# A change to a kernel

A Trainium2 kernel in raw Bass. Each change is traced through the code before it is run; then its result is given, and at the end why.

## The inputs

From the reference program:

~~~python
kernel_name = 'mk_flamingo_gated_d2_seqx_r8_33f818'
~~~

The reference program's inputs, by name, type and shape:

~~~text
x: float32 [64, 64, 128]
ctx_1024: float32 [64, 64, 128]
g_xattn: float32 [2]
g_ffn: float32 [2]
L0_xattn_Wg: float32 [128, 8]
L0_xattn_bg: float32 [8]
L0_xattn_W1: float32 [8, 128, 512]
L0_xattn_b1: float32 [8, 512]
L0_xattn_W2: float32 [8, 512, 128]
L0_xattn_b2: float32 [8, 128]
L0_ffn_gate_w: float32 [32, 128]
L0_ffn_gate_bias: float32 [32]
L0_ffn_w_gate: float32 [32, 64, 128]
L0_ffn_w_up: float32 [32, 64, 128]
L0_ffn_w_down: float32 [32, 128, 64]
L0_ffn_sh_gate: float32 [128, 128]
L0_ffn_sh_up: float32 [128, 128]
L0_ffn_sh_down: float32 [128, 128]
L1_xattn_W_Q: float32 [128, 128]
L1_xattn_b_Q: float32 [128]
L1_xattn_W_K: float32 [128, 128]
L1_xattn_b_K: float32 [128]
L1_xattn_W_V: float32 [128, 128]
L1_xattn_b_V: float32 [128]
L1_xattn_W_O: float32 [128, 128]
L1_xattn_b_O: float32 [128]
L1_ffn_W1: float32 [512, 128]
L1_ffn_b1: float32 [512]
L1_ffn_W2: float32 [128, 512]
L1_ffn_b2: float32 [128]
~~~

## The kernel

This version passes the check below. Parts that the changes do not touch are left out, as marked.

~~~python
from contextlib import ExitStack
import concourse.bass as bass
from concourse import mybir
F32 = mybir.dt.float32
F16 = mybir.dt.float16
I32 = mybir.dt.int32
U32 = mybir.dt.uint32
ALU = mybir.AluOpType
ACT = mybir.ActivationFunctionType
AX = mybir.AxisListType
P = 128
CT = 512
JT = CT // P
WSCALE = 64.0
EPS = 1e-5
SEQ = 64
HEADS, DK = 16, 8
# ... lines 18 to 22 left out
        self.eng, self.sem, self.n = eng, sem, 0
# ... lines 24 to 34 left out
def at_least(eng, sem, count):
    if isinstance(count, int) and count <= 0:
        return
    eng.wait_ge(sem, count)
# ... lines 39 to 49 left out
        self.hi = sb(name + "_hi", [P, depth, CT], F16)
        self.lo = sb(name + "_lo", [P, depth, CT], F16)
# ... lines 52 to 56 left out
        self.hi_ready = sem(name + "_hi_ready")
        self.lo_ready = sem(name + "_lo_ready")
def build_flamingo(nc, x_d, ctxT_d, g_xattn_d, g_ffn_d, wg_d, bg_d, w1_d, b1_d, w2_d, b2_d,
                   gate_w_d, gate_bias_d, w_gate_d, w_up_d, w_down_d, sh_gate_d, sh_up_d, sh_down_d,
                   wq_d, bq_d, wk_d, bk_d, wv_d, bv_d, wo_d, bo_d, f1_d, fb1_d, f2_d, fb2_d, out_d):
    T = x_d.shape[0]
    NT, NC = T // P, T // CT
# ... lines 64 to 70 left out
    NB = CT // SEQ
    BP = NB // 2
# ... lines 73 to 76 left out
    with ExitStack() as ctx:
        def sb(name, shape, dt):
            return ctx.enter_context(nc.sbuf_tensor(name, shape, dt))
        def sem(name):
            return ctx.enter_context(nc.semaphore(name))
        x_sb = sb("x_sb", [P, NT, P], F32)
        w1 = sb("w1", [P, 2, E8 * FC * P], F16)
        w2 = sb("w2", [P, 2, E8 * FC * P], F16)
# ... lines 85 to 101 left out
        bk_col = sb("bk_col", [P, 1], F32)
        bv_bc = sb("bv_bc", [P, P], F32)
        bv8 = sb("bv8", [P, NB * SEQ], F32)
# ... lines 105 to 111 left out
        ones16 = sb("ones16", [P, CT], F16)
        ident16 = sb("ident16", [P, P], F16)
# ... lines 114 to 121 stand in the diff
        tern_nhs = sb("tern_nhs", [P, 2], F32)
        staged = [sem("staged0"), sem("staged1")]
        split_hi_done = sem("split_hi_done")
        split_lo_done = sem("split_lo_done")
        small_loaded = sem("small_loaded")
        tern_loaded = sem("tern_loaded")
        const_ready = sem("const_ready")
# ... lines 129 to 131 left out
        tanh_ready = sem("tanh_ready")
        dve_chain = sem("dve_chain")
# ... lines 134 to 141 stand in the diff
        a_hh = halves[:, 0, 0:2 * FC * ROWS].rearrange("p (b k t) -> p b k t", b=2, k=FC)
        a_hl = halves[:, 0, 2 * FC * ROWS:].rearrange("p (b k t) -> p b k t", b=2, k=FC)
        a_yg = stage[:, 1, 0:TOP * CT].rearrange("p (k j d) -> p k j d", k=TOP, d=P)
        a_rows = sb("a_rows", [P, 4, 2, 2 * P], F16)
        a_xT = sb("a_xT", [P, 2, 2, ROWS], F16)
# ... lines 147 to 173 left out
        vbd_ready = sem("vbd_ready")
# ... lines 175 to 239 left out
        b_x_done = sem("b_x_done")
        c_q = sb("c_q", [P, CT], F32)
# ... lines 242 to 248 stand in the diff
        c_max = sb("c_max", [P, 2, HEADS], F32)
        w1_f32 = w1[:, :, :].bitcast(F32)
# ... lines 251 to 253 left out
        a_r4 = a_r[:, :, :, :].rearrange("p b (k m) t -> p (b k) (m t)", m=2)
        c_on = a_r4[:, 0, :].rearrange("p (j h k) -> p j h k", h=HEADS, k=DK)
        c_oh, c_ol = tern_neg[:, 0, 0:CT // 2].bitcast(F16), tern_neg[:, 0, CT // 2:].bitcast(F16)
        c_y = a_r4[:, 1, :].rearrange("p (j d) -> p j d", d=P)
        c_qp_ready = sem("c_qp_ready")
        c_q_ready = sem("c_q_ready")
        c_ql_ready = sem("c_ql_ready")
# ... lines 261 to 267 stand in the diff
        c_s_ready = sem("c_s_ready")
        c_shift_ready = sem("c_shift_ready")
# ... lines 270 to 272 left out
        c_o_ready = sem("c_o_ready")
# ... lines 274 to 280 left out
        d_g = w2[:, 0, :].bitcast(F32).rearrange("p (k t) -> p k t", k=FC)
        d_gh = w2[:, 1, 0:FC * CT].rearrange("p (k t) -> p k t", k=FC)
# ... lines 283 to 288 stand in the diff
        d_gl_ready = sem("d_gl_ready")
        d_y_ready = sem("d_y_ready")
# ... lines 291 to 322 left out
        a_ve = sb("a_ve", [P, NT], F32)
        a_rstd = sb("a_rstd", [P, NT], F32)
# ... lines 325 to 330 stand in the diff
        ps2 = ctx.enter_context(nc.psum_tensor("ps2", [P, 2, 512], F32))
        ps_out = ctx.enter_context(nc.psum_tensor("ps_out", [P, 512], F32))
# ... lines 333 to 338 left out
        A_JOBS = [(cols(w1, 0, H), w1_d[:, 0:H]), (cols(w1, H, H), w1_d[:, H:2 * H]),
                  (cols(w2, 0, H), w2_d[:, 0:H]), (cols(w2, H, H), w2_d[:, H:2 * H])]
        NA = len(A_JOBS)
        B_JOBS = [
# ... lines 343 to 348 left out
        NBJ = len(B_JOBS)
        SMALL = [
            (b1T[:, :], b1_d), (b2_bc[:, :], b2_d.partition_broadcast(P)),
            (bq_col[:, :], bq_d), (bk_col[:, :], bk_d), (fb1_col[:, :], fb1_d),
            (gates[:, 0:2], g_xattn_d.partition_broadcast(P)), (gates[:, 2:4], g_ffn_d.partition_broadcast(P)),
            (gbias_bc[:, :], gate_bias_d.partition_broadcast(P)), (bv_bc[:, :], bv_d.partition_broadcast(P)),
            (bo_bc[:, :], bo_d.partition_broadcast(P)), (fb2_bc[:, :], fb2_d.partition_broadcast(P)),
# ... lines 356 to 383 stand in the diff
        def slots(i):
            return MIDDLE if i < NC else LAST if i == NC else ENDS
        def has(c):
            return 0 <= c < NC
# ... lines 388 to 392 left out
        def m(use):
            return M[BANK[use]]
# ... lines 395 to 409 left out
        nB.used = (b_up_ready, NP)
        nC.used, nD.used = (c_qp_ready, 1), (d_h_ready, FC)
# ... lines 412 to 417 left out
        def _(sp):
            sp.dma_start(wg_f32[:, :], wg_d).then_inc(wg_loaded, 16)
            sp.dma_start(bg_bc[:, :], bg_d.partition_broadcast(P)).then_inc(wg_loaded, 16)
            for part, (first, last) in enumerate(STATS):
                sp.dma_start(ctx_half[part], ctxT_d[:, part * H:(part + 1) * H]).then_inc(ctx_loaded[part], 16)
                t = slice(first * JT, last * JT)
                sp.dma_start(x_sb[:, t, :], x_dram[:, t, :]).then_inc(x_part_loaded[part], 16)
            for n, (_, src) in enumerate(A_JOBS):
                if n == 3:
                    sp.wait_ge(a_logit_ready, 1)
                sp.dma_start(a_stage[n], src).then_inc(a_staged[n], 16)
            def load_small(jobs):
                with nc.allow_non_contiguous_dma(reason="small columns and broadcasts, once"):
                    for dst, src in jobs:
                        sp.dma_start(dst, src).then_inc(small_loaded, 16)
            load_small(SMALL[:EARLY_SMALL])
            for c in range(NC):
                sp.wait_ge(a_xlo_ready, c + 1)
                sp.dma_start(x_rows_t[:, c * JT:(c + 1) * JT, :], a_hl16[:, c % 2, :, :])\
                  .then_inc(a_rows_stored[c % 2], 16)
            def load_b_job(n):
                at = 0
                for (hi, _), src in B_JOBS[n]:
                    w = hi.shape[1]
                    sp.dma_start(b_stage[n % 2][:, at:at + w], src).then_inc(staged[n % 2], 16)
                    at += w
            for k in range(NTILE):
                if k == 0:
                    sp.wait_ge(a_slots_ready, 1)
# ... lines 447 to 449 left out
                if k == WDN_TILE:
                    sp.dma_start(wdn[:, 0:PAIRS * P], w_down_d).then_inc(wdn_loaded, 16)
                    sp.dma_start(wdn[:, PAIRS * P:NP * P], sh_down_d).then_inc(wdn_loaded, 16)
                if k == TERN_TILE - 5:
                    sp.dma_start(tern[:, 0, :], f1_d).then_inc(tern_loaded, 16)
                    sp.dma_start(tern[:, 1, :], f2_d).then_inc(tern_loaded, 16)
                if 4 <= k < 4 + len(SMALL) - EARLY_SMALL:
                    load_small(SMALL[EARLY_SMALL + k - 4:EARLY_SMALL + k - 3])
                sp.wait_ge(a_y_ready, k + 1)
                sp.dma_start(y_slots[k * ROWS:(k + 1) * ROWS, :].rearrange("(h p) d -> p h d", p=P),
                             a_y[:, k % 2, :, :]).then_inc(a_y_stored[k % 2], 16)
                for n in range(2, NBJ):
                    if k == b_job_tile(n - 2):
# ... lines 463 to 471 stand in the diff
            def store_comb(c):
                sp.wait_ge(b_cT_ready, c + 1)
                sp.dma_start(comb_rows[c % 2, :, :], b_cT[:, :]).then_inc(comb_stored, 16)
                sp.wait_ge(comb_stored, 16 * (c + 1))
            def load_spread(c, e):
                q = PAIRS * c + e
                at_least(sp, b_act_ready, q + 1 - RING)
                for half in range(2):
# ... lines 480 to 486 stand in the diff
                S = slots(i)
# ... lines 488 to 497 stand in the diff
        @block.gpsimd
        def _(pool):
            steps = [0]
            def step(ins):
                ins.then_inc(pool_step, 1)
                steps[0] += 1
                pool.wait_ge(pool_step, steps[0])
# ... lines 505 to 507 left out
            pool.tensor_copy(token16[:, :], token_i).then_inc(const_ready, 1)
            step(pool.iota(iota_t[:, :], [[ROWS, NTILE]], base=0, channel_multiplier=0))
            pool.tensor_copy(iota_f[:, :], iota_t[:, :]).then_inc(const_ready, 1)
            step(pool.iota(from8_i[:, :], [[-1, E8]], base=E8, channel_multiplier=0))
            pool.tensor_copy(from8[:, :], from8_i[:, :]).then_inc(const_ready, 1)
            step(pool.memset(below16[:, :], 1.0))
            pool.affine_select(out=below16[:, :], in_=below16[:, :], compare_op=ALU.is_gt, fill=0.0, base=0,
                               pattern=[[1, P]], channel_multiplier=-1).then_inc(const_ready, 1)
            step(pool.memset(ident16[:, :], 0.0))
            pool.affine_select(out=ident16[:, :], in_=ident16[:, :], compare_op=ALU.not_equal, fill=1.0, base=0,
                               pattern=[[-1, P]], channel_multiplier=1).then_inc(const_ready, 1)
            step(pool.memset(ident[:, :], 0.0))
            pool.affine_select(out=ident[:, :], in_=ident[:, :], compare_op=ALU.not_equal, fill=1.0, base=0,
                               pattern=[[-1, P]], channel_multiplier=1).then_inc(const_ready, 1)
            pool.memset(ones[:, :], 1.0).then_inc(const_ready, 1)
            pool.memset(ones16[:, :], 1.0).then_inc(const_ready, 1)
            pool.memset(unscale16[:, :], 1.0 / WSCALE).then_inc(const_ready, 1)
            pool.memset(half_pow[:, :], -0.5).then_inc(const_ready, 1)
            step(pool.memset(b_g4[:, :, :], 3e38))
# ... lines 527 to 540 stand in the diff
                    .then_inc(n.rstd_ready, 1)
                pool.wait_ge(n.rstd_ready, c + 1)
                pool.tensor_tensor(n.offset[:, :], n.neg_mean[:, :], n.rstd[:, :], ALU.mult)\
                    .then_inc(n.offset_ready, 1)
            def route_groups(c):
                TT = pool.tensor_tensor
# ... lines 547 to 552 left out
                TT(b_pairs[:, :, 2:6].rearrange("p g (a b) -> p g a b", a=2),
                   b_scb[:, :, 0, :].unsqueeze(3).to_broadcast(quad),
                   b_scb[:, :, 1, :].unsqueeze(2).to_broadcast(quad), ALU.add).then_inc(b_groups_ready, 1)
# ... lines 556 to 562 left out
            pool.wait_ge(const_ready, N_CONST)
# ... lines 564 to 567 left out
            def rows_lo(c):
                pool.wait_ge(a_xhi_ready, c + 1)
                pool.tensor_tensor(a_hl16[:, c % 2, :, P:2 * P], a_xn[c % 2], a_hl16[:, c % 2, :, 0:P],
                                   ALU.subtract).then_inc(a_xlo_ready, 1)
# ... lines 572 to 575 left out
            def gather_rows(k):
                at_least(pool, a_T_ready, k - 3)
                for h in range(2):
                    at = bass.IndirectOffsetOnAxis(ap=slot_token[:, 2 * k + h:2 * k + h + 1], axis=0)
                    pool.indirect_dma_start(a_rows[:, k % 4, h, :], None, x_rows, at)\
                        .then_inc(a_rows_loaded[k % 4], 16)
            for n in range(2):
                pool.wait_ge(a_rows_stored[n], 16 * NC // 2)
# ... lines 584 to 589 stand in the diff
                    pool.wait_ge(vbd_ready, 1)
                    pool.memset(c_vbd[0:SEQ, :, :, 0, DK:V9], 1.0).then_inc(vbd_ready, 1)
                    pool.memset(c_vbd[SEQ:P, :, :, 1, DK:V9], 1.0).then_inc(vbd_ready, 1)
            pool.wait_ge(vbd_ready, 3)
# ... lines 594 to 599 left out
            def combine(c):
                for k in range(TOP):
                    pool.wait_ge(a_weighed, TOP * (c - 1) + (k + 1))
                    if k == 1:
# ... lines 604 to 618 stand in the diff
                pool.tensor_tensor(c_ql[:, :], c_q[:, :], c_qh[:, :], ALU.subtract).then_inc(c_ql_ready, 1)
            def gelu_lo(c, k):
                pool.wait_ge(d_gh_ready, 2 * c + k // 2 + 1)
                at_least(pool, d_y_ready, c)
                pool.tensor_tensor(d_gl[:, k, :], d_g[:, k, :], d_gh[:, k, :], ALU.subtract).then_inc(d_gl_ready, 1)
# ... lines 624 to 632 left out
            for i in range(NC + 3):
                B, C, D, E = i, i - 1, i - 2, i - 3
                S = slots(i)
                for e in range(NP):
# ... lines 637 to 648 stand in the diff
                    if 0 <= E < NC - 1 and S["gelu_lo"] <= e < S["gelu_lo"] + 2:
                        gelu_lo(E, 2 * (e - S["gelu_lo"]))
                        gelu_lo(E, 2 * (e - S["gelu_lo"]) + 1)
# ... lines 652 to 667 left out
        def _(act):
            def a_split_hi(n):
                (hi, _), _ = A_JOBS[n]
                act.wait_ge(a_staged[n], 16)
                act.activation(hi, a_stage[n], ACT.Copy, scale=WSCALE).then_inc(split_hi_done, 1)
# ... lines 673 to 683 left out
            for c in range(NC):
# ... lines 685 to 688 left out
                for j in range(JT):
                    t = c * JT + j
                    last = act.activation(a_xn[c % 2][:, j, :], x_sb[:, t, :], ACT.Identity,
                                          bias=a_offset[:, t:t + 1], scale=a_rstd[:, t:t + 1])
                last.then_inc(a_xn_ready, 1)
                act.wait_ge(a_xn_ready, c + 1)
                act.activation(a_hl16[:, c % 2, :, 0:P], a_xn[c % 2], ACT.Copy).then_inc(a_xhi_ready, 1)
            for n in range(NA):
                a_split_hi(n)
            def gates_and_weights(step):
# ... lines 699 to 701 left out
                else:
                    act.wait_ge(small_loaded, 16 * len(SMALL))
                    act.activation(tg[:, :], gates[:, :], ACT.Tanh).then_inc(tanh_ready, 1)
                    act.activation(bqs_col[:, :], bq_col[:, :], ACT.Copy, scale=DK ** -0.5).then_inc(tanh_ready, 1)
            def normalise(n, c):
                act.wait_ge(n.offset_ready, c + 1)
                at_least(act, n.xT_ready, c)
                for j in range(JT):
                    last = act.activation(n.xn[:, j, :], xt(c, j), ACT.Identity, bias=n.offset[:, j:j + 1],
                                          scale=n.rstd[:, j:j + 1])
                last.then_inc(n.xn_ready, 1)
            def norm_hi(n, c):
                act.wait_ge(n.xT_ready, c + 1)
                at_least(act, n.used[0], n.used[1] * (c + 1 - n.depth))
# ... lines 716 to 725 stand in the diff
                act.activation(a_xT[:, m % 2, :, :], T16[m % 2], ACT.Copy).then_inc(a_xT_ready, 1)
            def relu(k):
# ... lines 728 to 732 left out
                if k == 0:
                    act.wait_ge(split_lo_done, NA)
                at_least(act, a_hh_ready, k - 1)
                at_least(act, a_hl_ready, k - 1)
                for f in range(FC):
                    if f % 2 == 0:
                        act.wait_ge(a_h_ready, k * 2 + (f // 2 + 1))
                    act.activation(a_r[:, k % 2, f, :], h_bank(k, f), ACT.Relu,
                                   bias=b1T[:, bass.ds(expert * FC + f, 1)], scale=1.0 / WSCALE)\
# ... lines 742 to 752 left out
            def weigh(c, k):
                for j in range(JT):
                    act.wait_ge(a_gathered[j], 16 * TOP * (c + 1))
                for j in range(JT):
                    last = act.activation(a_yg[:, k, j, :], a_yg[:, k, j, :], ACT.Copy,
                                          scale=a_tw[:, k, bass.ds(c * JT + j, 1)])
# ... lines 759 to 778 left out
            def query(c):
                act.wait_ge(c_qp_ready, c + 1)
                at_least(act, c_ql_ready, c)
                at_least(act, c_s_ready, BP * c)
                scale = DK ** -0.5 / WSCALE
                act.activation(c_q[:, :], m("q"), ACT.Identity, bias=bqs_col[:, 0:1], scale=scale)
                act.activation(c_qh[:, :], m("q"), ACT.Identity, bias=bqs_col[:, 0:1], scale=scale)\
                   .then_inc(c_q_ready, 1)
# ... lines 787 to 803 stand in the diff
            def probs_copy(c, p):
                act.wait_ge(c_pT_ready, BP * c + p + 1)
                at_least(act, c_o_ready, BP * c + p - 1)
                act.activation(c_pT[:, p % 2, :, :].rearrange("p (a h) t -> p a (h t)", a=2), SC[p][:, :, :],
                               ACT.Copy).then_inc(c_pT_copied, 1)
            def o_hi(c):
# ... lines 810 to 812 left out
                act.activation(c_oh[:, :], m("o_T"), ACT.Copy).then_inc(c_oh_ready, 1)
# ... lines 814 to 818 left out
            def gelu_hi_quarter(c, k):
                act.wait_ge(d_g_ready, FC * c + k + 1)
                at_least(act, d_y_ready, c)
                act.activation(d_gh[:, k, :], d_g[:, k, :], ACT.Copy).then_inc(d_gh_ready, 1)
            def gelu_hi(c, half):
# ... lines 824 to 833 left out
            for i in range(NC + 3):
                B, C, D, E = i, i - 1, i - 2, i - 3
                S = slots(i)
# ... lines 837 to 842 stand in the diff
                        if e == S["probs_T3"]:
                            probs_copy(D, 3)
                        if e == S["o_hi"]:
                            o_hi(D)
                    if has(C):
                        if e == S["normalise_C"]:
# ... lines 849 to 862 stand in the diff
                        if e == S["D_hi"]:
# ... lines 864 to 890 left out
        def _(dve):
            chain = Chain(dve, dve_chain)
            TT, TS, STT = dve.tensor_tensor, dve.tensor_scalar, dve.scalar_tensor_tensor
            def split_lo(n, job, src):
# ... lines 895 to 901 left out
                last.then_inc(split_lo_done, 1)
# ... lines 903 to 1154 left out
            dve.wait_ge(vbd_ready, 3)
# ... lines 1156 to 1192 left out
            def pair(c, e):
# ... lines 1194 to 1196 left out
                if e < PAIRS:
                    at_least(dve, b_act_ready, q + 1 - RING)
                    TT(b_su[:, q % RING, :], u_bank(n), b_silu[:, n % 2, :], ALU.mult).then_inc(b_u_used, 1)
                else:
                    at_least(dve, b_down_done, n + 1 - RING)
                    STT(out=b_act[:, n % RING, :], in0=u_bank(n), scalar=1.0 / WSCALE, in1=b_silu[:, n % 2, :],
                        op0=ALU.mult, op1=ALU.mult).then_inc(b_shared_ready, 1)
                    dve.wait_ge(b_shared_ready, c + 1)
                    dve.engine_nop().then_inc(b_u_used, 1)
            def b_update(c):
# ... lines 1207 to 1221 stand in the diff
                at_least(dve, c_shift_ready, BP * c + p - 1)
                dve.wait_ge(c_s_ready, BP * c + p + 1)
                chain(dve.tensor_reduce(top, s, AX.X, ALU.max))
                chain.sync()
                at_least(dve, c_pT_ready, BP * c + p - 1)
                TT(c_p[:, p % 2, :].rearrange("p (b h s) -> p b h s", b=2, s=SEQ), s,
                   top.unsqueeze(3).to_broadcast([P, 2, HEADS // 2, SEQ]), ALU.subtract).then_inc(c_shift_ready, 1)
            def heads_norm(c, p):
                dve.wait_ge(c_o_ready, BP * c + p + 1)
# ... lines 1231 to 1236 left out
                TT(c_on[:, p, :, :], o[:, :, 0:DK], c_rec[:, p % 2, :].unsqueeze(2).to_broadcast([P, HEADS, DK]),
                   ALU.mult).then_inc(c_on_ready, 1)
            def o_lo(c):
                dve.wait_ge(c_oh_ready, c + 1)
                at_least(dve, c_y_ready, c)
                TT(c_ol[:, :], m("o_T"), c_oh[:, :], ALU.subtract).then_inc(c_ol_ready, 1)
            def c_update(c):
                dve.wait_ge(c_y_ready, c + 1)
                STT(out=c_y[:, :, :], in0=m("project").rearrange("p (j d) -> p j d", d=P), scalar=1.0 / WSCALE,
                    in1=bo_bc[:, :].unsqueeze(1).to_broadcast([P, JT, P]), op0=ALU.mult, op1=ALU.add).then_inc(c_y_used, 1)
                dve.wait_ge(c_y_used, c + 1)
                STT(out=xchunk(c), in0=c_y[:, :, :], scalar=tg[:, GX1:GX1 + 1], in1=xchunk(c), op0=ALU.mult,
                    op1=ALU.add).then_inc(c_x_done, 1)
            def gelu_lo_quarter(c, k):
                dve.wait_ge(d_gh_ready, 2 * c + k + 1)
                at_least(dve, d_y_ready, c)
                TT(d_gl[:, k, :], d_g[:, k, :], d_gh[:, k, :], ALU.subtract).then_inc(d_gl_ready, 1)
            def d_update(c):
# ... lines 1255 to 1260 left out
                STT(out=x_out[:, :, :], in0=d_y[:, :, :], scalar=tg[:, GF1:GF1 + 1], in1=xchunk(c), op0=ALU.mult,
                    op1=ALU.add).then_inc(d_x_ready, 1)
# ... lines 1263 to 1268 left out
            for i in range(NC + 3):
                B, C, D, E = i, i - 1, i - 2, i - 3
                S = slots(i)
                chain.restart()
# ... lines 1273 to 1278 stand in the diff
                                heads_norm(D, p)
                        if e == S["o_lo"]:
# ... lines 1281 to 1288 left out
                    if has(E) and e == S["d_update"]:
                        d_update(E)
                    if has(C):
                        if e == S["norm_C"]:
                            dve.wait_ge(b_x_done, C + 1)
# ... lines 1294 to 1301 stand in the diff
                            norm(nB, B + 1)
# ... lines 1303 to 1322 left out
        def _(pe):
# ... lines 1324 to 1350 left out
            pe.wait_ge(const_ready, N_CONST)
# ... lines 1352 to 1419 left out
            def route(c):
# ... lines 1421 to 1423 left out
                for j in range(JT):
                    t = slice(j * P, (j + 1) * P)
                    out = m("route")[:, j * E32:(j + 1) * E32]
                    hi, lo = nB.hi[:, c % 2, t], nB.lo[:, c % 2, t]
# ... lines 1428 to 1437 left out
            def gate_up(c, e):
                n = NP * c + e
                x = (nB.hi[:, c % 2, :], nB.lo[:, c % 2, :])
                if e == 0:
                    pe.wait_ge(nB.hi_ready, c + 1)
                    pe.wait_ge(nB.lo_ready, c + 1)
                    at_least(pe, b_u_used, n)
                if e < 2 and c >= 2:
                    pe.wait_ge(c_pT_copied, BP * (c - 2) + 2 + e)
# ... lines 1447 to 1466 left out
            def query(c):
                take(BANK["q"], c_q_ready, c + 1)
                pe.wait_ge(nC.hi_ready, c + 1)
                pe.wait_ge(nC.lo_ready, c + 1)
                split_mm(m("q"), wpart(watt, 0), (nC.hi[:, 0, :], nC.lo[:, 0, :])).then_inc(c_qp_ready, 1)
            def key(c):
                take(BANK["k"], c_k_ready, c + 1)
                pe.wait_ge(cx["C"]["hi_ready"], c + 1)
                pe.wait_ge(cx["C"]["lo_ready"], c + 1)
                split_mm(m("k"), wpart(watt, 1), (cx["C"]["hi"][:, :], cx["C"]["lo"][:, :]))\
                    .then_inc(c_kp_ready, 1)
            def values(c):
                take(BANK["v"], c_v_ready, c + 1)
                w = [[watt[:, part, 2 * P:3 * P].rearrange("p (n o k) -> p n o k", o=2, k=DK)[:, :, odd, :]
                      for odd in range(2)] for part in range(2)]
                for b in range(NB):
                    t = slice(b * SEQ, (b + 1) * SEQ)
                    for term, (x, part) in enumerate((("hi", 0), ("hi", 1), ("lo", 0))):
                        for odd in range(2):
                            last = pe.matmul(m("v")[odd * SEQ:odd * SEQ + SEQ, b * SEQ:(b + 1) * SEQ],
                                             cx["C"][x][:, t], w[part][odd], start=(term == 0), stop=(term == 2))
                last.then_inc(c_vp_ready, 1)
            def scores(c, p, part):
                if part == 1:
                    pe.wait_ge(c_sa_ready, BP * c + p + 1)
# ... lines 1492 to 1498 stand in the diff
                    at_least(pe, c_pT_copied, BP * c)
# ... lines 1500 to 1504 left out
                else:
                    pe.wait_ge(c_pT_copied, BP * c + 1)
                at = part * 4 * SEQ
                for term, (qs, k) in enumerate(((c_qh, 0), (c_qh, 1), (c_ql, 0))):
                    for q in (2 * part, 2 * part + 1):
                        rows = slice(32 * q, 32 * q + 32)
# ... lines 1511 to 1514 left out
                last.then_inc((c_sa_ready, c_s_ready)[part], 1)
            def probs_T(c, p):
                pe.wait_ge(c_exp_ready, BP * c + p + 1)
# ... lines 1518 to 1521 left out
            def weighted(c, p):
                if p % 2 == 0:
                    take(0, c_on_ready, BP * c + p + 1)
                elif p == 1:
                    if has(c + 1):
                        pe.wait_ge(b_x_done, c + 2)
                    at_least(pe, c_on_ready, BP * c)
                else:
# ... lines 1530 to 1536 stand in the diff
                    for half in range(2):
                        last = pe.matmul(o_bank(p)[half * SEQ:half * SEQ + SEQ, o:o + 2 * V9],
                                         c_pT[:, p % 2, h, half * SEQ:half * SEQ + SEQ],
                                         c_vbd[:, 2 * p + half, pair, :, :].rearrange("p a b -> p (a b)"),
                                         start=True, stop=True)
                last.then_inc(c_o_ready, 1)
            def o_T(c):
                take(BANK["o_T"], c_ol_ready, c + 1)
                pe.wait_ge(c_on_ready, BP * (c + 1))
# ... lines 1546 to 1557 left out
            def d_hidden(c, k):
                if k in (0, 3):
                    take(0, d_g_ready, FC * c + k + 1)
                else:
                    pe.wait_ge(c_pT_copied, BP * c + 3)
                    if has(c + 2):
                        pe.wait_ge(b_u_used, NP * (c + 2) + PAIRS)
                pe.wait_ge(nD.hi_ready, c + 1)
                pe.wait_ge(nD.lo_ready, c + 1)
                w = wt1[:, k * P:(k + 1) * P]
                pe.matmul(H_BANK[k], w, nD.hi[:, 0, :], start=True, stop=False)
                pe.matmul(H_BANK[k], w, nD.lo[:, 0, :], start=False, stop=True).then_inc(d_h_ready, 1)
# ... lines 1570 to 1581 left out
            def d_out(c):
# ... lines 1583 to 1597 left out
            for i in range(NC + 3):
                B, C, D, E = i, i - 1, i - 2, i - 3
                S = slots(i)
                for e in range(NP):
                    if has(C) and e == S["scores0"]:
                        scores(C, 0, 0)
                    if has(B):
                        if B > 0 or e >= AHEAD:
# ... lines 1606 to 1611 stand in the diff
                        for p in (2, 3):
                            if e == S["weighted"][p - 2]:
                                weighted(D, p)
# ... lines 1615 to 1619 left out
                    if has(D):
                        if e == S["o_T"]:
                            o_T(D)
                        if e == S["project"]:
# ... lines 1624 to 1634 stand in the diff
                        if e == S["T_B"]:
                            norm_T(nB, B + 1)
# ... lines 1637 to 1670 left out
def kernel(**inputs):
# ... lines 1672 to 1676 left out
    T = a["x"].shape[0] * a["x"].shape[1]
# ... lines 1678 to 1681 left out
    w1, w2 = a["L0_xattn_W1"], a["L0_xattn_W2"]
# ... lines 1683 to 1711 left out
~~~

## The check

Each version is built for the chip and then run in the instruction-level simulator with its race detector on. The run must end, and the outputs must be finite and agree with the reference within bounds. A version can fail by a data race, a semaphore race, a deadlock, NaN or inf, wrong values, a read of memory that it has not written, or a refusal by the build. The simulator fills memory that was never written with NaN and refuses most reads of bytes that still belong to an earlier tile.

## Change 1, to the kernel above

~~~diff
--- before.py
+++ after.py
@@ -114,8 +114,6 @@
         below16 = sb("below16", [P, P], F16)
         unscale16 = sb("unscale16", [1, P], F16)
         tri = sb("tri", [P, 8, 8], F32)
-        hm = sb("hm", [P, 4, 4], F32)
-        headmask = sb("headmask", [P, 4], F32)
         half_pow = sb("half_pow", [P, NT], F32)
         tern_sum = sb("tern_sum", [P, 2], F32)
         tern_hs = sb("tern_hs", [P, 2], F32)
@@ -134,8 +132,8 @@
         nB, nC, nD = (Norm(n, sb, sem, depth) for n, depth in (("B", 2), ("C", 1), ("D", 1)))
         cx = {}
         for s in ("C",):
-            cx[s] = dict(f=sb(f"cx{s}_f", [P, CT], F32), hi=sb(f"cx{s}_hi", [P, CT], F16),
-                         lo=sb(f"cx{s}_lo", [P, CT], F16), loaded=sem(f"cx{s}_loaded"),
+            cx[s] = dict(hi=sb(f"cx{s}_hi", [P, CT], F16), lo=sb(f"cx{s}_lo", [P, CT], F16),
+                         loaded=[sem(f"cx{s}_loaded{n}") for n in range(4)],
                          hi_ready=sem(f"cx{s}_hi_ready"), lo_ready=sem(f"cx{s}_lo_ready"))
         a_r = sb("a_r", [P, 2, FC, ROWS], F32)
         halves = stage[:, :, :].bitcast(F16)
@@ -242,7 +240,7 @@
         c_qh = sb("c_qh", [P, CT], F16)
         c_ql = sb("c_ql", [P, CT], F16)
         c_k = sb("c_k", [P, CT], F32)
-        c_khl = sb("c_khl", [P, 2, CT], F16)
+        c_vin = sb("c_vin", [P, CT], F32)
         cbuf = sb("cbuf", [P, 4 * CT + NB * HEADS * V9], F32)
         c_km = cbuf[:, 0:4 * CT].bitcast(F16).rearrange("p (h r t) -> p h r t", h=2, r=4)
         c_vbd = cbuf[:, 4 * CT:].rearrange("p (b n o k) -> p b n o k", b=NB, n=HEADS // 2, o=2)
@@ -261,7 +259,6 @@
         c_kp_ready = sem("c_kp_ready")
         c_k_ready = sem("c_k_ready")
         c_kl_ready = sem("c_kl_ready")
-        c_km_ready = sem("c_km_ready")
         c_vp_ready = sem("c_vp_ready")
         c_v_ready = sem("c_v_ready")
         c_sa_ready = sem("c_sa_ready")
@@ -283,6 +280,15 @@
         d_gl = w2[:, 1, FC * CT:].rearrange("p (k t) -> p k t", k=FC)
         d_y = a_r4[:, 2, :].rearrange("p (j d) -> p j d", d=P)
         x_out = a_r4[:, 3, :].rearrange("p (j d) -> p j d", d=P)
+        cx_f = [a_r4[:, n, :] for n in range(4)]
+        c_vout = [w2[:, 0, :].bitcast(F32)[:, n * CT:(n + 1) * CT] for n in range(4)]
+        c_khl = [w2[:, 1, 2 * n * CT:2 * (n + 1) * CT].rearrange("p (h t) -> p h t", h=2) for n in range(4)]
+        k_stored = [sem(f"k_stored{n}") for n in range(4)]
+        v_stored = [sem(f"v_stored{n}") for n in range(4)]
+        km_zeroed = sem("km_zeroed")
+        km_loaded = sem("km_loaded")
+        v_loaded = sem("v_loaded")
+        c_vbd_ready = sem("c_vbd_ready")
         d_h_ready = sem("d_h_ready")
         d_g_ready = sem("d_g_ready")
         d_gh_ready = sem("d_gh_ready")
@@ -325,6 +331,8 @@
         x_rows = nc.dram_tensor("x_rows", (T, 2 * P), F16).ap()
         x_rows_t = x_rows.rearrange("(n p) d -> p n d", p=P)
         y_slots = nc.dram_tensor("y_slots", (NTILE * ROWS, P), F32).ap()
+        k_rows = nc.dram_tensor("k_rows", (NC, P, 2, CT), F16).ap()
+        v_rows = nc.dram_tensor("v_rows", (NC, P, CT), F32).ap()
         comb_rows = nc.dram_tensor("comb_rows", (2, E32, CT), F32).ap()
         b_sp = stage[:, 0, :].rearrange("p (n t) -> p n t", n=RING)
         ps4 = ctx.enter_context(nc.psum_tensor("ps4", [P, 4, 512], F32))
@@ -356,28 +364,28 @@
         ]
         EARLY_SMALL = 2
         STATS = (0, 3), (3, NC)
-        N_CONST = 12
+        N_CONST = 11
         GX0, GF0, GX1, GF1 = 0, 2, 1, 3
         ROUND = 12582912.0
         def xt(c, j):
             return x_sb[:, bass.ds(c * JT + j, 1), :].rearrange("p a d -> p (a d)")
         def xchunk(c):
             return x_sb[:, bass.ds(c * JT, JT), :]
-        MIDDLE = dict(scores0=16, probs_T3=0, weighted=(1, 2), heads_norm=(1, 1), norm_C=0, rstd_C=1,
-                 normalise_C=2, T_C=3, C_hi=3, C_lo=3, q_pe=5, q_act=6, q_lo=7, ctx_hi=0, ctx_lo=1, k_pe=6,
-                 k_act=8, k_lo=9, masks=11, v_pe=8, v_dve=7, gelu_hi=0, gelu_lo=2, d_out=5, d_update=5, o_T=3,
+        MIDDLE = dict(scores0=16, probs_T3=0, weighted=(1, 2), heads_norm=(1, 1), norm_C=0, rstd_C=1, v_in=9, v_load=3, k_load=4,
+                 normalise_C=2, T_C=3, C_hi=3, C_lo=3, q_pe=5, q_act=6, q_lo=7,
+                 gelu_hi=0, gelu_lo=2, d_out=5, d_update=5, o_T=3,
                  o_hi=5, o_lo=5, project=6, c_update=7, norm_D=7, rstd_D=8, normalise_D=9, T_D=11, D_hi=13,
                  D_lo=14, weigh=4, combine=5, norm_B=6, rstd_B=6, normalise_B=8, T_B=10, B_hi=10, B_lo=10,
                  route=12, score=12, groups=12, mask=13, top=15, gather=17)
-        LAST = dict(scores0=16, probs_T3=0, weighted=(1, 2), heads_norm=(1, 1), norm_C=0, rstd_C=1,
-                 normalise_C=2, T_C=3, C_hi=3, C_lo=3, q_pe=5, q_act=6, q_lo=7, ctx_hi=0, ctx_lo=1, k_pe=6,
-                 k_act=8, k_lo=9, masks=11, v_pe=8, v_dve=7, gelu_hi=0, gelu_lo=2, d_out=9, d_update=9, o_T=3,
+        LAST = dict(scores0=16, probs_T3=0, weighted=(1, 2), heads_norm=(1, 1), norm_C=0, rstd_C=1, v_in=9, v_load=3, k_load=4,
+                 normalise_C=2, T_C=3, C_hi=3, C_lo=3, q_pe=5, q_act=6, q_lo=7,
+                 gelu_hi=0, gelu_lo=2, d_out=9, d_update=9, o_T=3,
                  o_hi=5, o_lo=5, project=6, c_update=7, norm_D=7, rstd_D=8, normalise_D=9, T_D=11, D_hi=13,
                  D_lo=14, weigh=4, combine=5, norm_B=6, rstd_B=6, normalise_B=8, T_B=10, B_hi=10, B_lo=10,
                  route=12, score=12, groups=12, mask=13, top=15, gather=17)
-        ENDS = dict(scores0=16, probs_T3=0, weighted=(1, 2), heads_norm=(1, 1), norm_C=0, rstd_C=1,
-                 normalise_C=2, T_C=3, C_hi=3, C_lo=3, q_pe=5, q_act=6, q_lo=7, ctx_hi=0, ctx_lo=1, k_pe=6,
-                 k_act=8, k_lo=9, masks=11, v_pe=8, v_dve=7, gelu_hi=0, gelu_lo=2, d_out=9, d_update=9, o_T=3,
+        ENDS = dict(scores0=16, probs_T3=0, weighted=(1, 2), heads_norm=(1, 1), norm_C=0, rstd_C=1, v_in=9, v_load=3, k_load=4,
+                 normalise_C=2, T_C=3, C_hi=3, C_lo=3, q_pe=5, q_act=6, q_lo=7,
+                 gelu_hi=0, gelu_lo=2, d_out=9, d_update=9, o_T=3,
                  o_hi=5, o_lo=5, project=6, c_update=7, norm_D=7, rstd_D=8, normalise_D=9, T_D=11, D_hi=13,
                  D_lo=14, weigh=4, combine=5, norm_B=6, rstd_B=6, normalise_B=8, T_B=10, B_hi=10, B_lo=10,
                  route=12, score=12, groups=12, mask=13, top=15, gather=17)
@@ -463,9 +471,29 @@
                         sp.wait_ge(split_lo_done, NA + n - 1)
                         load_b_job(n)
             def load_ctx(s, c):
-                at_least(sp, cx[s]["hi_ready"], c)
-                at_least(sp, cx[s]["lo_ready"], c)
-                sp.dma_start(cx[s]["f"][:, :], ctxT_d[:, bass.ds(c * CT, CT)]).then_inc(cx[s]["loaded"], 16)
+                at_least(sp, cx[s]["hi_ready"], c - 3)
+                at_least(sp, cx[s]["lo_ready"], c - 3)
+                sp.dma_start(cx_f[c % 4], ctxT_d[:, bass.ds(c * CT, CT)]).then_inc(cx[s]["loaded"][c % 4], 16)
+            def store_kv(c):
+                sp.wait_ge(c_kl_ready, c + 1)
+                sp.dma_start(k_rows[c, :, :, :], c_khl[c % 4]).then_inc(k_stored[c % 4], 16)
+                sp.wait_ge(c_v_ready, c + 1)
+                sp.dma_start(v_rows[c, :, :], c_vout[c % 4]).then_inc(v_stored[c % 4], 16)
+            def load_v(c):
+                if c == 0:
+                    for n in range(4):
+                        sp.wait_ge(k_stored[n], 16 * NC // 4)
+                        sp.wait_ge(v_stored[n], 16 * NC // 4)
+                    sp.wait_ge(km_zeroed, 1)
+                at_least(sp, c_vbd_ready, c)
+                sp.dma_start(c_vin[:, :], v_rows[c, :, :]).then_inc(v_loaded, 16)
+            def load_k(c, n):
+                if n == 0:
+                    at_least(sp, c_s_ready, BP * c)
+                for group in (2 * n % 4, 2 * n % 4 + 1):
+                    r = n // 2
+                    rows = slice(32 * group + DK * r, 32 * group + DK * (r + 1))
+                    sp.dma_start(c_km[rows, :, r, :], k_rows[c, rows, :, :]).then_inc(km_loaded, 16)
             def store(c):
                 sp.wait_ge(d_x_ready, c + 1)
                 sp.dma_start(out_dram[:, bass.ds(c * JT, JT), :], x_out[:, :, :]).then_inc(stored, 16)
@@ -480,7 +508,8 @@
                     row = comb_rows[c % 2, 2 * e + half, :].partition_broadcast(SEQ)
                     sp.dma_start(b_sp[half * SEQ:(half + 1) * SEQ, q % RING, :], row)\
                       .then_inc(b_sp_loaded[q % RING], 16)
-            load_ctx("C", 0)
+            for c in range(4):
+                load_ctx("C", c)
             store_comb(0)
             for i in range(NC + 3):
                 B, E = i, i - 3
@@ -488,10 +517,20 @@
                 for e in range(PAIRS):
                     if has(B):
                         load_spread(B, e)
-                    if e == S["ctx_lo"] + 4 and 1 <= i < NC:
-                        load_ctx("C", i)
+                    if i == 0 and e >= 6 and e % 2 == 0:
+                        store_kv(e // 2 - 3)
+                        if e // 2 + 1 < NC:
+                            load_ctx("C", e // 2 + 1)
+                    if has(i - 1):
+                        if e == S["v_load"]:
+                            load_v(i - 1)
+                        if S["k_load"] <= e < S["k_load"] + 8:
+                            load_k(i - 1, e - S["k_load"])
                     if e == min(S["d_update"] + 4, PAIRS - 1) and has(E):
                         store(E)
+                if i == 0:
+                    for c in (NC - 3, NC - 2, NC - 1):
+                        store_kv(c)
                 if has(B + 1):
                     store_comb(B + 1)
             sp.wait_ge(stored, 16 * NC)
@@ -527,14 +566,6 @@
             step(pool.memset(tri[:, :, :], 1.0))
             pool.affine_select(out=tri[:, :, :], in_=tri[:, :, :], compare_op=ALU.is_gt, fill=0.0, base=0,
                                pattern=[[1, 8], [-1, 8]], channel_multiplier=0).then_inc(const_ready, 1)
-            v = hm[:, :, :]
-            step(pool.memset(v, 1.0))
-            step(pool.affine_select(out=v, in_=v, compare_op=ALU.is_ge, fill=0.0, base=0,
-                                    pattern=[[-32, 4], [-8, 4]], channel_multiplier=1))
-            step(pool.affine_select(out=v, in_=v, compare_op=ALU.is_ge, fill=0.0, base=7,
-                                    pattern=[[32, 4], [8, 4]], channel_multiplier=-1))
-            step(pool.tensor_tensor(hm[:, 0:2, :], hm[:, 0:2, :], hm[:, 2:4, :], ALU.add))
-            pool.tensor_tensor(headmask[:, :], hm[:, 0, :], hm[:, 1, :], ALU.add).then_inc(const_ready, 1)
             def rstd(n, c):
                 pool.wait_ge(n.var_ready, c + 1)
                 pool.tensor_tensor(n.rstd[:, :], n.var_eps[:, :], half_pow[:, 0:JT], ALU.pow)\
@@ -584,6 +615,10 @@
             pool.wait_ge(a_slots_ready, 1)
             for k in range(NTILE):
                 gather_rows(k)
+                if k == 20:
+                    pool.wait_ge(vbd_ready, 3)
+                    pool.wait_ge(split_lo_done, NA + NBJ)
+                    pool.memset(cbuf[:, 0:4 * CT], 0.0).then_inc(km_zeroed, 1)
                 if k == 3:
                     pool.memset(c_vbd[:, :, :, :, :], 0.0).then_inc(vbd_ready, 1)
                 if k == 4:
@@ -604,15 +639,6 @@
                         pool.wait_ge(a_half_added, c)
                     pool.tensor_tensor(xchunk(c), a_yg[:, k, :, :], xchunk(c), ALU.add)\
                         .then_inc((a_half_added, a_x_done)[k], 1)
-            def ctx_lo(s, c):
-                pool.wait_ge(cx[s]["hi_ready"], c + 1)
-                at_least(pool, cx[s]["used"][0], cx[s]["used"][1] * c)
-                pool.tensor_tensor(cx[s]["lo"][:, :], cx[s]["f"][:, :], cx[s]["hi"][:, :], ALU.subtract)\
-                    .then_inc(cx[s]["lo_ready"], 1)
-            def key_lo(c):
-                pool.wait_ge(c_k_ready, c + 1)
-                at_least(pool, c_km_ready, 4 * c)
-                pool.tensor_tensor(c_khl[:, 1, :], c_k[:, :], c_khl[:, 0, :], ALU.subtract).then_inc(c_kl_ready, 1)
             def query_lo(c):
                 pool.wait_ge(c_q_ready, c + 1)
                 at_least(pool, c_s_ready, BP * c)
@@ -637,12 +663,8 @@
                     if has(C):
                         if e == S["rstd_C"]:
                             rstd(nC, C)
-                        if e == S["ctx_lo"]:
-                            ctx_lo("C", C)
                         if e == S["q_lo"]:
                             query_lo(C)
-                        if e == S["k_lo"]:
-                            key_lo(C)
                     if has(D):
                         if e == S["rstd_D"]:
                             rstd(nD, D)
@@ -716,10 +738,10 @@
                 at_least(act, n.lo_ready, c + 1 - n.depth)
                 act.activation(n.hi[:, c % n.depth, :], m("T_" + n.name), ACT.Copy).then_inc(n.hi_ready, 1)
             def ctx_hi(s, c):
-                act.wait_ge(cx[s]["loaded"], 16 * (c + 1))
+                act.wait_ge(cx[s]["loaded"][c % 4], 16 * (c // 4 + 1))
                 at_least(act, cx[s]["used"][0], cx[s]["used"][1] * c)
                 at_least(act, cx[s]["lo_ready"], c)
-                act.activation(cx[s]["hi"][:, :], cx[s]["f"][:, :], ACT.Copy).then_inc(cx[s]["hi_ready"], 1)
+                act.activation(cx[s]["hi"][:, :], cx_f[c % 4], ACT.Copy).then_inc(cx[s]["hi_ready"], 1)
             def copy_T(k, m):
                 act.wait_ge(a_T_ready, k + 1)
                 at_least(act, a_h_ready, 2 * (k - 1))
@@ -787,17 +809,17 @@
             def key(c):
                 act.wait_ge(c_kp_ready, c + 1)
                 at_least(act, c_kl_ready, c)
-                at_least(act, c_km_ready, 4 * c)
+                at_least(act, k_stored[c % 4], 16 * (c // 4))
                 act.activation(c_k[:, :], m("k"), ACT.Identity, bias=bk_col[:, 0:1], scale=1.0 / WSCALE)
-                act.activation(c_khl[:, 0, :], m("k"), ACT.Identity, bias=bk_col[:, 0:1],
+                act.activation(c_khl[c % 4][:, 0, :], m("k"), ACT.Identity, bias=bk_col[:, 0:1],
                                scale=1.0 / WSCALE).then_inc(c_k_ready, 1)
-            def key_mask(c, r):
-                if r == 0:
-                    act.wait_ge(c_k_ready, c + 1)
-                    act.wait_ge(c_kl_ready, c + 1)
-                    at_least(act, c_s_ready, BP * c)
-                act.activation(c_km[:, :, r, :], c_khl[:, :, :], ACT.Copy, scale=headmask[:, r:r + 1])\
-                   .then_inc(c_km_ready, 1)
+            def values_in(c):
+                act.wait_ge(v_loaded, 16 * (c + 1))
+                at_least(act, c_o_ready, BP * c)
+                for odd, rows in ((0, slice(0, SEQ)), (1, slice(SEQ, P))):
+                    last = act.activation(c_vbd[rows, :, :, odd, 0:DK].rearrange("p b n k -> p (b n) k"),
+                                          c_vin[rows, :].rearrange("p (n k) -> p n k", k=DK), ACT.Copy)
+                last.then_inc(c_vbd_ready, 1)
             def exps(c, p):
                 act.wait_ge(c_shift_ready, BP * c + p + 1)
                 act.activation(c_p[:, p % 2, :], c_p[:, p % 2, :], ACT.Exp).then_inc(c_exp_ready, 1)
@@ -837,6 +859,11 @@
                 for e in range(NP):
                     if has(B) and (B > 0 or e >= AHEAD):
                         silu(B, e)
+                    if i == 0 and e % 2 == 0:
+                        if e < 2 * NC:
+                            ctx_hi("C", e // 2)
+                        if e > 0:
+                            key(e // 2 - 1)
                     if 0 <= E < NC - 1 and S["gelu_hi"] <= e < S["gelu_hi"] + 2:
                         gelu_hi(E, e - S["gelu_hi"])
                     if has(D):
@@ -849,14 +876,10 @@
                             normalise(nC, C)
                         if e == S["C_hi"]:
                             norm_hi(nC, C)
-                        if e == S["ctx_hi"]:
-                            ctx_hi("C", C)
                         if e == S["q_act"]:
                             query(C)
-                        if e == S["k_act"]:
-                            key(C)
-                        if S["masks"] <= e < S["masks"] + 4:
-                            key_mask(C, e - S["masks"])
+                        if e == S["v_in"]:
+                            values_in(C)
                     if has(D):
                         if e == S["normalise_D"]:
                             normalise(nD, D)
@@ -1207,15 +1230,17 @@
                 dve.wait_ge(b_down_done, NP * (c + 1))
                 STT(out=xchunk(c), in0=ps_out[:, :].rearrange("p (j d) -> p j d", d=P),
                     scalar=tg[:, GF0:GF0 + 1], in1=xchunk(c), op0=ALU.mult, op1=ALU.add).then_inc(b_x_done, 1)
+            def ctx_lo(s, c):
+                dve.wait_ge(cx[s]["hi_ready"], c + 1)
+                TT(cx[s]["lo"][:, :], cx_f[c % 4], cx[s]["hi"][:, :], ALU.subtract).then_inc(cx[s]["lo_ready"], 1)
+            def key_lo(c):
+                dve.wait_ge(c_k_ready, c + 1)
+                TT(c_khl[c % 4][:, 1, :], c_k[:, :], c_khl[c % 4][:, 0, :], ALU.subtract).then_inc(c_kl_ready, 1)
             def values(c):
                 dve.wait_ge(c_vp_ready, c + 1)
-                at_least(dve, c_o_ready, BP * c)
-                for odd, rows in ((0, slice(0, SEQ)), (1, slice(SEQ, P))):
-                    out = c_vbd[rows, :, :, odd, 0:DK].rearrange("p b n k -> p (b n) k")
-                    last = STT(out=out, in0=m("v")[rows, :].rearrange("p (n k) -> p n k", k=DK),
-                               scalar=1.0 / WSCALE, in1=bv8[rows, :].rearrange("p (n k) -> p n k", k=DK),
-                               op0=ALU.mult, op1=ALU.add)
-                last.then_inc(c_v_ready, 1)
+                at_least(dve, v_stored[c % 4], 16 * (c // 4))
+                STT(out=c_vout[c % 4], in0=m("v"), scalar=1.0 / WSCALE, in1=bv8[:, :], op0=ALU.mult,
+                    op1=ALU.add).then_inc(c_v_ready, 1)
             def shift(c, p):
                 s = SC[p][:, :, :].rearrange("p b (h s) -> p b h s", s=SEQ)
                 top = c_max[:, p % 2, :].rearrange("p (b h) -> p b h", b=2)
@@ -1273,6 +1298,13 @@
                 for e in range(NP):
                     if has(B) and (B > 0 or e > 1):
                         pair(B, e)
+                    if i == 0 and e % 2 == 0:
+                        if e > 0:
+                            values(e // 2 - 1)
+                        if e < 2 * NC:
+                            ctx_lo("C", e // 2)
+                        if e > 0:
+                            key_lo(e // 2 - 1)
                     if has(D):
                         for p in (2, 3):
                             if e == S["heads_norm"][p - 2]:
@@ -1294,8 +1326,6 @@
                             norm(nC, C)
                         if e == S["C_lo"]:
                             norm_lo(nC, C)
-                        if e == S["v_dve"]:
-                            values(C)
                     if has(B + 1):
                         if e == S["norm_B"]:
                             dve.wait_ge(a_x_done, B + 2)
@@ -1492,7 +1522,7 @@
                 elif p == 0:
                     for s in (c_q_ready, c_ql_ready):
                         pe.wait_ge(s, c + 1)
-                    pe.wait_ge(c_km_ready, 4 * (c + 1))
+                    pe.wait_ge(km_loaded, 16 * 16 * (c + 1))
                     for bank in (1, 2):
                         take(bank, c_pT_copied, BP * (c + 1))
                 elif p == 1:
@@ -1530,7 +1560,7 @@
                     pe.wait_ge(c_on_ready, BP * c + p - 1)
                 pe.wait_ge(c_pT_copied, BP * c + p + 1)
                 if p == 0:
-                    pe.wait_ge(c_v_ready, c + 1)
+                    pe.wait_ge(c_vbd_ready, c + 1)
                 for h in range(HEADS // 2):
                     pair = head_pair(h)
                     o = pair * 2 * V9
@@ -1606,6 +1636,9 @@
                             gate_up(B, e)
                         if e >= LAG:
                             down(B, e - LAG)
+                    if i == 0 and e % 2 == 1:
+                        key(e // 2)
+                        values(e // 2)
                     if has(D):
                         if e == S["probs_T3"]:
                             probs_T(D, 3)
@@ -1624,11 +1657,6 @@
                             project(D)
                     if has(E) and e == S["d_out"]:
                         (d_out_quarters if E == NC - 1 else d_out)(E)
-                    if has(C):
-                        if e == S["k_pe"]:
-                            key(C)
-                        if e == S["v_pe"]:
-                            values(C)
                     if has(D) and e == S["T_D"]:
                         norm_T(nD, D)
                     if has(B + 1):
~~~

### Trace

1. Hunks, in order.
 - `hm` and `headmask` are dropped.
 - `cx["C"]` loses `f` and gets four `loaded` semaphores.
 - `c_khl` becomes `c_vin`, [P, CT] F32.
 - `c_km_ready` goes.
 - New views: `cx_f` on `a_r4`, `c_vout` on w2[:, 0], `c_khl` on w2[:, 1]. New semaphores: `k_stored`, `v_stored`, `km_zeroed`, `km_loaded`, `v_loaded`, `c_vbd_ready`.
 - DRAM `k_rows` and `v_rows` are added.
 - `N_CONST` goes from 12 to 11, and the slot tables change.
 - SP gets `load_ctx`, `store_kv`, `load_v`, `load_k` and their placement.
 - Pool loses the mask build, `ctx_lo` and `key_lo`, and gains a memset of cbuf[:, 0:4*CT] at tile 20.
 - ACT gets `ctx_hi` and `key` in i=0, and `values_in` replaces `key_mask`.
 - DVE gets `ctx_lo`, `key_lo` and `values` in i=0.
 - PE computes all keys and values in i=0; scores wait on `km_loaded` and weighted on `c_vbd_ready`.

2. Sizes. `store_kv(e // 2 - 3)` at e=6..14 covers 0..4, and the tail covers NC-3..NC-1, so NC=8 and PAIRS=16 cover every chunk once. `b_shared_ready` counts one per chunk, so NP=17. ACT at even e runs `ctx_hi` 0..7 (e=0..14) and `key` 0..7 (e=2..16). PE at odd e runs 0..7 (e=1..15). DVE matches. w2 is 8*4*128 = 4096 F16 per part; as F32 that is 2048, four slots of 512, and four `c_khl` slots of 1024 F16 fill the other part. `a_r4` has four rows of 512. All views fit.

3. Constants. The printed `const_ready` increments are token16, iota_f, from8, below16, ident16, ident, ones, ones16, unscale16, half_pow and tri: 11. Correct.

4. First write into the aliases. Does any phase-A reader of `a_r` or w2 remain? SP issues `load_ctx` only after `sp.wait_ge(a_y_ready, k + 1)` for the last tile; that output depends on every read of `a_r`. `key(0)` waits `c_kp_ready`, and `values(0)` waits `c_vp_ready`; both come from PE matmuls after the last w2 matmul, and the skill page on TensorE states that matmuls complete in program order. Closed.

5. Context ring. `load_ctx(4)` overwrites slot 0 after `hi_ready` >= 1 and `lo_ready` >= 1, both counting chunk 0. `load_ctx(7)` waits for 4, which is chunk 3. `loaded[c % 4]` is waited at 16*(c//4+1), with one DMA in flight per semaphore, so partial counts of two DMAs cannot mix. DVE `ctx_lo` drops the `used` wait but waits `hi_ready` c+1, given by an ACT step that waited `used`. The definition of `used` is left out; its role is unchanged.

6. Deadlock in i=0? PE e=1: key(0) needs ctx_hi(0) and ctx_lo(0), placed at e=0. ACT e=2: ctx_hi(1) needs values(0) from PE e=1. DVE e=2: values(0), ctx_lo(1), key_lo(0), each fed by PE e=1 or ACT e=2. PE e=3 takes the banks released at e=2. Would values(0) wait for key(0)'s reader? Only if k and v share a bank; ACT's key(0) sits behind ctx_hi(1), so sharing would hang. BANK is left out, so this remains open.

7. Middle trip. SP e=6: store_kv(0) needs key_lo(0) from DVE e=2, and load_ctx(4) follows; ACT uses it at e=8. SP e=12: store_kv(3) needs key_lo(3) from e=8, and load_ctx(7) is used at e=14. ACT key(4) at e=10 waits `k_stored[0]` >= 16, issued at SP e=6; key(7) at e=16 waits `k_stored[3]`, issued at e=12. SP never waits for a DVE step that needs a spread row not yet issued: DVE is due only at e=10 when SP is at e=14.

8. Interleaving with `T_B` at e=10 and `route` at e=12. At PE e=10, norm_T may wait for key(4) or values(4) readers at e=10; these follow silu(10) and pair(10), whose gate_up(10) is issued before norm_T. Route at e=12 is alike. PE e=13 takes banks after the score at e=12. Does DVE e=16 or ACT e=16 block PE? gate_up(16) precedes anything PE prints at e=16. The lines for the next chunk's comb transpose are left out.

9. Last trip of i=0. After e=15 SP runs store_kv(5), (6), (7), needing key_lo(7) at DVE e=16, which needs PE e=15, ACT e=16 and, ahead of them in the queues, silu(16) and pair(16) with gate_up(16) at PE e=16. Then `store_comb(1)` continues. Closed.

10. Key path. n=0..7 gives groups (0,1) or (2,3) and r = n//2: 16 DMAs of 16 counts. PE waits 256*(c+1). `load_k(c+1, 0)` is issued after `c_s_ready` >= BP*(c+1), itself after PE passed the earlier wait, so increments cannot stand in for one another. Rows 32*group+8r..+7 are exactly the removed headmask's rows, and the other rows stay zero from the memset. The zeroing precedes: `load_v(0)` at e=3 waits `km_zeroed`, and load_k starts at e=4. DMA reads of `k_rows` follow the waits on `k_stored` at 32 each, as the Trainium skill's DMA page requires for a DMA that reads what an earlier one wrote.

11. Value path. `load_v(c)` waits `c_vbd_ready` >= c, so `c_vin` is free. `values_in` waits `v_loaded` and `c_o_ready` BP*c; weighted p=3 of that previous chunk is at PE e=2, ahead of e=9. Is the write ordered after Pool's zeros and ones? DVE's own wait no longer serves ACT, but Pool waits `vbd_ready` 3 before the memset that raises `km_zeroed`, and SP waits for that before `load_v(0)`. Column layout b, n, k matches `m("v")`; (b n) merges since 8*18 = 144. Scaling and bias stay in the STT on `m("v")`, which has one PSUM input. Legal.

12. Pool stall at k=20. Pool waits `split_lo_done` >= NA+NBJ before gathering tile 21. If any B job is split at a tile past 20, phase A would stop. `b_job_tile` and NBJ are left out; the constant looks matched to that schedule but cannot be checked. Readers of a staging area in cbuf would be covered by this wait, since lo follows hi.

13. Later reuse. `d_g` (w2) and `c_on`, `c_y`, `d_y`, `x_out` (`a_r4`) need weighted or scores of chunk 0. Those need `km_loaded` or `c_vbd_ready`, which follow load_v(0)'s wait for all stores, hence all `ctx_hi`, `key_lo` and `values`. The small columns: ACT waited all of `small_loaded`; the writer of `bv8` is left out.

14. Space shrinks: 2 KiB + 2 KiB go and 2 KiB arrives. Semaphores grow by about 18; the total cannot be formed.

15. Forecast: no printed line fails. The riskiest access is `values_in` into `c_vbd`, closed by Pool's `vbd_ready` wait before `km_zeroed`. The residual risk is a hang, from the k=20 wait or a shared k/v bank, both resting on lines left out. A pass is expected.

Verdict before the run: it passes the check (chance of passing: 75 in 100).

### Result

The version passed the check.

## Why change 1 passed

A near version failed with a data race:

~~~text
RaceCondition: Serialization hazard (Pool instruction with Q7 core 0 writing SBUF partitions 64-79 then Pool instruction with Q7 core 4 writing SBUF partitions 64-79): the earlier instruction is Pool instruction #49 and engine Pool is only synchronized with Pool instructions through #45 when the current instruction issues; two Q7 cores both reading, or both writing, the same 16 SBUF partitions at the same time can corrupt data and hang the Pool engine (seen on trn2 hardware). Make the Pool engine wait for the earlier instruction's completion before it issues the current one.
Earlier instruction:
[cut]
~~~

From that version to this one:

~~~diff
--- before.py
+++ after.py
@@ -617,4 +617,5 @@
                 gather_rows(k)
                 if k == 20:
+                    pool.wait_ge(vbd_ready, 3)
                     pool.wait_ge(split_lo_done, NA + NBJ)
                     pool.memset(cbuf[:, 0:4 * CT], 0.0).then_inc(km_zeroed, 1)
~~~

The easiest place to break was Pool against itself. The change adds `pool.memset(cbuf[:, 0:4 * CT], 0.0)` at `k == 20`. It starts at partition 0, so Q7 core 4 writes partitions 64-79. At `k == 4` the kernel issues `pool.memset(c_vbd[SEQ:P, :, :, 1, DK:V9], 1.0)`. It starts at partition 64, so core 0 writes 64-79. The columns differ, but the message forbids two cores writing the same 16 partitions at once.

The near version lacked only `pool.wait_ge(vbd_ready, 3)` in front of the new memset. Its message reports core 0, then core 4, on 64-79; the earlier instruction, #49, is that ones memset, the only one of the three memsets covered by the added wait that starts at partition 64. `pool.wait_ge(split_lo_done, NA + NBJ)` stood there too and did not order the pair. With `vbd_ready` at 3, the zero fill and both ones memsets have completed.

The deciding rule comes from the message. The Trainium skill's GPSIMD page agrees that consecutive Pool instructions are no barrier between cores. Before the change, the ones memsets were followed in the printed code by gathers, then by `pool.wait_ge(vbd_ready, 3)` after the loop. The new memset sits ahead of that wait. A simulator pass settles nothing about the chip.

The trace in hindsight. Step 11 names the deciding line, but for the wrong cause: it uses it to order ACT's `values_in`, and no step tests Pool's own cores against each other.

Step 11 is also false in "DVE's own wait no longer serves ACT". `dve.wait_ge(vbd_ready, 3)` stands before DVE's `values`, whose `c_v_ready` leads through `store_kv`, `v_stored` and `load_v` to `v_loaded`, which ACT awaits.

Step 14's "about 18" is false: 3 more `loaded`, 8 stored and 4 others, less `c_km_ready`, make 14.

Steps 4, 5, 6, 8, 12 and 13 rest partly on left-out lines. The pass settles that neither the k=20 wait nor k/v bank sharing hangs, and that the semaphores fit.

To carry over. When a Pool compute instruction is moved or added ahead of an existing wait, map the Q7 cores from each operand's start partition and check that earlier Pool writes (for an output) or reads (for an input) of the same 16 partitions by another core are waited for, even where the columns differ.
